# A change to a kernel

A Trainium2 kernel in raw Bass. Each change is traced through the code before it is run; then its result is given, and at the end why.

## The inputs

From the reference program:

~~~python
kernel_name = 'mk_conv_preact_d2_conv_nchw64_r2_238195'
~~~

The reference program's inputs, by name, type and shape:

~~~text
x: float32 [4, 32, 128, 128]
L0_conv_W_in: float32 [255, 32]
L0_conv_W_dw: float32 [85, 1, 3, 3]
L0_conv_fft_weight: float32 [85, 1, 1, 8, 5]
L0_conv_W_out: float32 [32, 85]
L1_conv_W_in: float32 [255, 32]
L1_conv_W_dw: float32 [85, 1, 3, 3]
L1_conv_fft_weight: float32 [85, 1, 1, 8, 5]
L1_conv_W_out: float32 [32, 85]
~~~

## The kernel

This version passes the check below. Parts that the changes do not touch are left out, as marked.

~~~python
from contextlib import ExitStack
import numpy as np
import concourse.bass as bass
import concourse.mybir as mybir
F32 = mybir.dt.float32
F16 = mybir.dt.float16
I32 = mybir.dt.int32
ALU = mybir.AluOpType
ACT = mybir.ActivationFunctionType
AX = mybir.AxisListType
LAYERS = 2
B, C, H, W = 4, 32, 128, 128
HID = 85
P = 8
Q = 4
BW = W // Q
TH, TW = 16, 8
PIX = TH * TW
STRIPS = BW // TW
TPS = H // TH
TPI = STRIPS * TPS
# ... lines 22 to 24 left out
SC = (H + 2) * TW
SW = H * TW
IW = H * BW
GC = Q * HID
# ... lines 29 to 32 left out
SS = XS * WS
EPS = 1e-5
# ... lines 35 to 41 stand in the diff
GROUPS = [((HI, 0, HI), (HI, 1, HI)),
          ((HI, 0, LO), (HI, 1, LO)),
          ((LO, 0, HI), (LO, 1, HI)),
          ((HI, -1, HI), (HI, -1, LO))]
PASSES = [(A, -1), (A, 0), (A, 1), (BB, -1), (BB, 0), (BB, 1), (T, -1)]
NPASS = len(PASSES)
ORDER = (0, 1, -1)
PROJECTIONS = 3
TAPS = 11
PLACED = PROJECTIONS + TAPS
# ... lines 52 to 63 stand in the diff
            return ctx.enter_context(nc.sbuf_tensor(name, shape, dt))
# ... lines 65 to 79 stand in the diff
        wdw = [r[:, 3 * HID:] for r in raw]
        fft = [sb(f"fft{i}", [KH, HID]) for i in range(LAYERS)]
        vh = sb("vh", [128, 9, HID], F16)
        vl = sb("vl", [128, 9, HID], F16)
        wh = sb("wh", [128, 3 * HID], F16)
        wl = sb("wl", [128, 3 * HID], F16)
        amax = sb("amax", [128, LAYERS, 3])
        top = sb("top", [3, LAYERS])
        spread = sb("spread", [3, LAYERS, 3])
# ... lines 89 to 92 left out
        cw = [sb(f"cw{i}", [128, NPASS, HID], F16) for i in range(LAYERS)]
        pw = [sb(f"pw{i}", [128, 2, HID], F16) for i in range(LAYERS)]
        weff = [sb(f"weff{i}", [128, HID]) for i in range(LAYERS)]
        wo = [sb(f"wo{i}", [HID, C]) for i in range(LAYERS)]
        gsc = [sb(f"gsc{i}", [128, 1]) for i in range(LAYERS)]
        osc = [sb(f"osc{i}", [128, 1]) for i in range(LAYERS)]
        st = [sb(f"st{i}", [128, 2 * STRIPS, 6]) for i in range(LAYERS)]
        gathered = sb("gathered", [128, Q, 2 * STRIPS * 6])
        inside = sb("inside", [128, 2])
        mv = sb("mv", [128, len(STATS), 2])
# ... lines 103 to 105 left out
        rstd = sb("rstd", [128, len(STATS)])
        rstd_edge = sb("rstd_edge", [128, len(STATS), 2])
# ... lines 108 to 110 left out
        g = sb("g", [128, 2, GC])
        y32 = sb("y32", [128, 2, GC])
# ... lines 113 to 119 stand in the diff
        ps_u = [bank("ps_u0"), bank("ps_u1")]
        ps_g, ps_z, ps_ft, ps_o = (bank(n) for n in ("ps_g", "ps_z", "ps_ft", "ps_o"))
        s_id = sem("s_id")
        s_basis = sem("s_basis")
        s_fold_in = sem("s_fold_in")
# ... lines 125 to 130 stand in the diff
        s_amax = sem("s_amax")
        s_turned = sem("s_turned")
        s_spread = sem("s_spread")
        s_top = sem("s_top")
# ... lines 135 to 141 stand in the diff
        s_wl = sem("s_wl")
        s_vh = sem("s_vh")
        s_vl = sem("s_vl")
        s_table = sem("s_table")
        s_st = sem("s_st")
        s_sent = sem("s_sent")
        s_gathered = sem("s_gathered")
        s_mv = sem("s_mv")
# ... lines 150 to 155 left out
        s_norm = sem("s_norm")
        s_cleared = sem("s_cleared")
        s_out_edge = sem("s_out_edge")
        s_edge = sem("s_edge")
        s_xn = sem("s_xn")
# ... lines 161 to 167 stand in the diff
        s_z = sem("s_z")
        s_y = sem("s_y")
# ... lines 170 to 176 left out
        s_ft = sem("s_ft")
        s_o = sem("s_o")
        s_res = sem("s_res")
        s_out = [sem(f"s_out{i}") for i in range(2)]
        block = ctx.enter_context(nc.Block())
        def need(eng, semaphore, value):
            if value > 0:
                eng.wait_ge(semaphore, value)
        def steps():
            return range(-LEAD, TILES + DRAIN)
        def live(i, offset):
            return 0 <= i + offset < TILES
        def layer(tile):
            return tile // LT
        def place(strip):
            return strip // (B * STRIPS), strip // STRIPS % B, strip % STRIPS
        def staged(i, parts_of_a_strip):
            if i < 0:
                at = 2 * (i + LEAD)
                return 1, [p for p in parts_of_a_strip.values() if at <= p < at + 2 or i == -1 and p > at]
# ... lines 197 to 232 stand in the diff
            def load_image(b):
                sp.dma_start(x[:, b, :, :].rearrange("p r w -> p (r w)"),
                             x_in[:, b * IW:(b + 1) * IW]).then_inc(s_x[b], 16)
            for k in range(STRIPS):
                rows = H // STRIPS
                sp.dma_start(x[:, 0, rows * k:rows * k + rows, :].rearrange("p r w -> p (r w)"),
                             x_in[:, rows * BW * k:rows * BW * (k + 1)]).then_inc(s_x0[k], 16)
            sp.dma_start(edge[0][:, 0, :, :], edges_in[:, 0, :, :]).then_inc(s_edge_in[0], 16)
            sp.dma_start(bas[:, :, :], basis).then_inc(s_basis, 16)
            sp.dma_start(inv[:, :, :], inverse).then_inc(s_basis, 16)
            for l in range(LAYERS):
                sp.dma_start(wo[l][:, :], w_out[l]).then_inc(s_wo, 16)
# ... lines 245 to 256 stand in the diff
            for strip in (ALL - 2, ALL - 1):
                store(sp, strip)
            for parity in s_out:
                sp.wait_ge(parity, 16 * B * STRIPS // 2)
        @block.tensor
# ... lines 262 to 278 stand in the diff
                at = TW * (1 + TH * (i % TPS) + dy)
                return stack[(i // TPS) % 2][0:rows, kind, q, at:at + PIX]
            def conv(i, q):
                w = cw[layer(i)]
                for m, (kind, dy) in enumerate(PASSES):
                    rows = 3 * C if kind == T else 128
                    mm(ps_s[i % 2][:, HID * q:HID * (q + 1)], pixels(kind, i, q, dy, rows), w[0:rows, m, :],
                       start=(q == 0 and m == 0), stop=False)
            def project(bank, which, i, bands):
                for q in bands:
# ... lines 289 to 310 stand in the diff
                    need(pe, s_f, i - 1)
# ... lines 312 to 325 stand in the diff
                    need(pe, s_gelu, i)
# ... lines 327 to 336 stand in the diff
                    project(ps_u[(i + 3) % 2], 0, i + 3, range(Q)).then_inc(s_u, 1)
                if live(i, 0):
                    project(ps_g, 1, i, range(Q // 2, Q)).then_inc(s_gate, 1)
                    conv(i, 2)
                if live(i, 2):
# ... lines 342 to 347 left out
                    mm(ps_z[:, 0:GC], bas[:, 0, :], ul[:, k, :], start=False, stop=True).then_inc(s_z, 1)
                if live(i, 0):
# ... lines 350 to 352 left out
                    mm(s[:, 0:GC], inv[:, 0, :], yh[:, k, :], start=False, stop=False)
                    mm(s[:, 0:GC], inv[:, 1, :], yh[:, k, :], start=False, stop=False)
                    need(pe, s_yl, i + 1)
                    mm(s[:, 0:GC], inv[:, 0, :], yl[:, k, :], start=False, stop=True).then_inc(s_s, 1)
        @block.scalar
# ... lines 358 to 372 stand in the diff
                return slice(C * group, C * group + C)
            def projection(l, k):
                act.wait_ge(s_wh, l + 1)
# ... lines 376 to 391 stand in the diff
                elif n < PROJECTIONS + 8:
# ... lines 393 to 423 stand in the diff
                    need(act, s_u, i + 4)
                    need(act, s_z, i + 2)
                    nc.scalar.activation(uh[:, k, :], ps_u[k][:, 0:GC], ACT.Copy, scale=US).then_inc(s_uh, 1)
                if live(i, 0):
                    need(act, s_gate, i + 1)
                    need(act, s_f, i - 1)
                    nc.scalar.activation(g[:, i % 2, :], ps_g[:, 0:GC], ACT.Gelu,
                                         scale=gsc[layer(i)][:, 0:1]).then_inc(s_gelu, 1)
                if live(i, 2):
                    need(act, s_y, i + 3)
                    need(act, s_s, i + 1)
                    nc.scalar.activation(yh[:, i % 2, :], y32[:, i % 2, :], ACT.Copy).then_inc(s_yh, 1)
# ... lines 436 to 443 left out
                if 64 <= i < LT - 8 and i % TPS in (0, TPS - 1):
                    placing(1, 2 * (i // TPS - 8) + (i % TPS == TPS - 1))
        @block.gpsimd
        def _(pool):
            nc.gpsimd.memset(power[:, :], -0.5).then_inc(s_power, 1)
            pool.wait_ge(s_power, 1)
# ... lines 450 to 460 stand in the diff
            def root(e):
                pool.wait_ge(s_var, e + 1)
# ... lines 463 to 470 stand in the diff
                if side:
                    dst, src = edge[1][C:128, b, 0, :], out_edge[0:128 - C, 1, :]
                else:
# ... lines 474 to 483 stand in the diff
                    need(pool, s_s, i + 1)
                    need(pool, s_yh, i + 3)
                    nc.gpsimd.tensor_tensor(yl[:, k, :], y32[:, k, :], yh[:, k, :], ALU.subtract).then_inc(s_yl, 1)
                for e, at in GATHER.items():
                    if i == at:
                        send(e)
                    if i == at + READ:
                        gather(e)
# ... lines 492 to 494 left out
                if 0 <= strip < B * STRIPS and strip % STRIPS in (0, STRIPS - 1):
                    b, side = strip // STRIPS, strip % STRIPS // (STRIPS - 1)
# ... lines 497 to 501 left out
        def _(dve):
            links = [0]
            v = nc.vector
            def link(ins):
                links[0] += 1
                ins.then_inc(s_chain, 1)
                dve.wait_ge(s_chain, links[0])
            def maxima(l):
                dve.wait_ge(s_w[l], 32)
                for k, (rows, w) in enumerate(((128, win[l]), (128, wdw[l]), (KH, fft[l][:, :]))):
                    last = v.tensor_reduce(amax[0:rows, l, k:k + 1], w, AX.X, ALU.max, apply_absolute_value=True)
                last.then_inc(s_amax, 1)
            def turned(l):
# ... lines 515 to 521 stand in the diff
                v.tensor_scalar(tops[:, l, 0:1], every[:, 0:1], 1e-30, None, ALU.max)
                link(v.tensor_reduce(tops[:, l, 1:2], every[:, 1:3], AX.X, ALU.max))
                link(v.tensor_scalar(tops[:, l, 1:2], tops[:, l, 1:2], 1e-30, None, ALU.max))
                link(v.tensor_scalar(p2[:, l, :].bitcast(I32), tops[:, l, :].bitcast(I32), 0x7F800000, None,
                                     ALU.bitwise_and))
                link(v.reciprocal(ip2[:, l, :], p2[:, l, :]))
                v.tensor_scalar(gsc[l][:, :], p2[:, l, 0:1], 1.0 / SS, None, ALU.mult)
                v.tensor_scalar(osc[l][:, :], p2[:, l, 0:1], p2[:, l, 1:2], 1.0 / SS, ALU.mult, ALU.mult)
            def scale(l):
                v.tensor_scalar(win[l], win[l], ip2[:, l, 0:1], WS, ALU.mult, ALU.mult).then_inc(s_scaled, 1)
            def merge(l):
                taps = wdw[l].rearrange("p (t o) -> p t o", t=9)
                dve.wait_ge(s_scaled, l + 1)
                v.scalar_tensor_tensor(taps, taps, ip2[:, l, 1:2],
                                       win[l][:, None, 0:HID].broadcast_to([128, 9, HID]),
# ... lines 537 to 575 stand in the diff
            def refine(e):
                dve.wait_ge(s_root, e + 1)
                v.tensor_scalar(nr[:, 1:2], nr[:, 0:1], nr[:, 0:1], ve[:, 0:1], ALU.mult, ALU.mult).then_inc(s_nr1, 1)
            def refine_more(e):
                dve.wait_ge(s_nr1, e + 1)
                v.tensor_scalar(nr[:, 2:3], nr[:, 1:2], -0.5, 1.5, ALU.mult, ALU.add).then_inc(s_nr2, 1)
            def inverse_root(e):
                dve.wait_ge(s_nr2, e + 1)
                v.tensor_scalar(rstd[:, e:e + 1], nr[:, 2:3], nr[:, 0:1], XS, ALU.mult, ALU.mult).then_inc(s_rstd, 1)
# ... lines 585 to 598 stand in the diff
                        dve.wait_ge(s_edge_in[min(b, 1)], 16)
# ... lines 600 to 614 stand in the diff
            for i in range(2):
                v.memset(parts[i][:, :, :, 0:TW], 0.0).then_inc(s_zero, 1)
                v.memset(parts[i][:, :, :, SC - TW:SC], 0.0).then_inc(s_zero, 1)
            for l in range(LAYERS):
# ... lines 619 to 646 stand in the diff
                    need(dve, s_s, i)
# ... lines 648 to 667 stand in the diff
                    if part == 0:
                        norm(strip)
                    else:
                        lo_part(strip, ORDER[part // 2 - 1])
                if live(i, 3):
# ... lines 673 to 675 left out
                    v.scalar_tensor_tensor(ul[:, k, :], ps_u[k][:, 0:GC], US, uh[:, k, :],
                                           ALU.mult, ALU.subtract).then_inc(s_ul, 1)
                if live(i, 2):
                    k = i % 2
                    need(dve, s_z, i + 3)
                    need(dve, s_yl, i + 1)
                    v.tensor_tensor(y32[:, k, :].rearrange("p (q o) -> p q o", q=Q),
# ... lines 683 to 695 stand in the diff
def fourier():
    yy, xx = np.meshgrid(np.arange(P), np.arange(P), indexing="ij")
    comps, sources, seen = [], [], set()
    for kh in range(P):
        for kw in range(P // 2 + 1):
# ... lines 701 to 705 left out
            src = [(kh, kw), mirror] if kw in (0, P // 2) else [(kh, kw)]
# ... lines 707 to 715 left out
def constants():
    basis, sources = fourier()
    full = np.zeros((PIX, PIX))
    for pix in range(PIX):
        r, c = divmod(pix, TW)
        full[pix, (r // P) * P * P:(r // P + 1) * P * P] = basis[(r % P) * P + c]
    full *= BS
    def split(m):
        hi = m.astype(np.float16)
        return hi, (m - hi.astype(np.float64)).astype(np.float16)
    fold = np.zeros((KH, 128), np.float32)
# ... lines 727 to 733 stand in the diff
    from concourse.bass_utils import run_bass_kernel_spmd
    x = np.asarray(inputs["x"]).reshape(B, C, H, Q, BW).transpose(3, 1, 0, 2, 4)
    edges = np.zeros((Q, C, B, 2, H), x.dtype)
    edges[1:, :, :, 0] = x[:-1, ..., -1]
    edges[:-1, :, :, 1] = x[1:, ..., 0]
    arrays = {"x": np.ascontiguousarray(x).reshape(Q * C, B * IW), "edges": edges.reshape(Q * C, B, 2, H)}
    for l in range(LAYERS):
        raw = {k: np.asarray(inputs[f"L{l}_conv_{k}"]) for k in ("W_in", "W_dw", "fft_weight", "W_out")}
        w_in = np.tile(raw["W_in"].T, (Q, 1))
        w_dw = np.broadcast_to(raw["W_dw"].reshape(HID, 9).T.reshape(9 * HID), (Q * C, 9 * HID))
        arrays[f"w_raw{l}"] = np.ascontiguousarray(np.concatenate([w_in, w_dw], 1))
        arrays[f"w_fft{l}"] = np.ascontiguousarray(raw["fft_weight"].reshape(HID, -1).T)
        arrays[f"w_out{l}"] = np.ascontiguousarray(raw["W_out"].T)
    arrays.update(constants())
    nc = bacc.Bacc("TRN2", target_bir_lowering=False, num_devices=1)
    ap = {k: nc.dram_tensor("in_" + k, a.shape, mybir.dt.from_np(a.dtype), kind="ExternalInput").ap()
          for k, a in arrays.items()}
# ... lines 751 to 757 stand in the diff
~~~

## The check

Each version is built for the chip and then run in the instruction-level simulator with its race detector on. The run must end, and the outputs must be finite and agree with the reference within bounds. A version can fail by a data race, a semaphore race, a deadlock, NaN or inf, wrong values, a read of memory that it has not written, or a refusal by the build. The simulator fills memory that was never written with NaN and refuses most reads of bytes that still belong to an earlier tile. The race detector takes semaphore waits and drains, with what follows from them, as order. Queue order serves between TensorE's matmuls and transposes, except in the row-tile case below; on another engine it does not order a compute instruction's write after an earlier compute instruction's read, whatever the distance. It also counts as data races, when nothing orders them, two engines on one PSUM bank and 32-partition quadrant, reads included; two matmuls from different row tiles of one tiling mode into one bank and quadrant; and two Pool instructions in which different Q7 cores both read or both write the same 16 partitions, the cores being counted from each operand's start partition. A wait on an engine's compute instruction covers its earlier compute instructions. Most reads of SBUF or PSUM bytes last written under another tensor's name are refused, padding included.

## Change 1, to the kernel above

~~~diff
--- before.py
+++ after.py
@@ -35,7 +35,8 @@
 HI, LO = 0, 1
 LEAD = 3
 DRAIN = 4
-WARM = 40
+WARM = 24
+OUT = 4
 KH = P * (P // 2 + 1)
 A, BB, T = range(3)
 KINDS = 3
@@ -52,12 +53,13 @@
 PAIRS_HI = [(k, q) for k in (0, 1, 3) for q in range(Q)]
 PAIRS_LO = [(2, q) for q in range(Q)]
 THIRDS = [(k, q) for q in range(Q) for k in range(3)]
-FIRST_LOADS = [(PAIRS_HI[i::3], PAIRS_LO[i::3], THIRDS[i::3]) for i in range(3)]
-STATS = [(0, 0), (0, 1), (0, 2), (1, 0), (0, 3), (1, 1), (1, 2), (1, 3)]
-GATHER = {2: 23, 3: 36, 4: 55, 5: 68, 6: 100, 7: 132}
-GATHER[1] = 0
-READ, AGGREGATE = 2, 5
-def build(nc, x_in, edges_in, w_raw, w_fft, w_out, basis, inverse, eye32, fold, sums, y_out):
+PIECES = ((0, 72), (72, H))
+FIRST_LOADS = [(PAIRS_HI[i::2], PAIRS_LO[i::2], THIRDS[i::2]) for i in range(2)]
+STATS = [(0, 0), (0, 1), (1, 0), (0, 2), (1, 1), (0, 3), (1, 2), (1, 3)]
+GATHER = {1: 8, 2: 36, 3: 40, 4: 68, 5: 72, 6: 100, 7: 132}
+READ, AGGREGATE = 1, 4
+SUMMING = {1: range(8), 2: (21, 23, 25, 29, 31, 33, 37, 39), 3: (53, 55, 57, 61, 63, 65, 69, 71)}
+def build(nc, x_in, edges_in, w_raw, w_fft, w_out, basis, inverse, squares, fold, sums, y_out):
     ctx = ExitStack()
     with ctx:
         def sb(name, shape, dt=F32):
@@ -65,15 +67,19 @@
         def sem(name):
             return ctx.enter_context(nc.semaphore(name))
         x = sb("x", [128, B, H, BW])
-        edge = [sb(f"edge{i}", [128, B, 2, H]) for i in range(LAYERS)]
+        edge1 = sb("edge1", [128, B, 2, H])
         out_edge = sb("out_edge", [128, 2, H])
         xn = sb("xn", [128, H, TW + 2])
         parts = [sb(f"parts{i}", [128, 2, 3, SC], F16) for i in range(2)]
         stack = [sb(f"stack{i}", [128, KINDS, Q, SC], F16) for i in range(2)]
         yo = [sb(f"yo{i}", [128, SW]) for i in range(2)]
+        edge = [yo[0][:, :].rearrange("p (b s h) -> p b s h", b=B, s=2), edge1]
         bas = sb("bas", [128, 2, 128], F16)
         inv = sb("inv", [128, 2, 128], F16)
-        id32 = sb("id32", [128, 128])
+        squares_sb = sb("squares_sb", [128, 2, 128])
+        id32, same = squares_sb[:, 0, :], squares_sb[:, 1, :]
+        own = sb("own", [128, Q])
+        apart = sb("apart", [128, Q, 2 * STRIPS * 6])
         fold_sb = sb("fold_sb", [KH, 128])
         raw = [sb(f"raw{i}", [128, 12 * HID]) for i in range(LAYERS)]
         win = [r[:, 0:3 * HID] for r in raw]
@@ -113,7 +119,7 @@
         yh = sb("yh", [128, 2, GC], F16)
         yl = sb("yl", [128, 2, GC], F16)
         f = sb("f", [128, 2, GC])
-        ft = sb("ft", [HID, 4, Q, 128])
+        ft = sb("ft", [HID, 2 * OUT, Q, 128])
         def bank(name):
             return ctx.enter_context(nc.psum_tensor(name, [128, 512], F32))
         ps_s = [bank("ps_s0"), bank("ps_s1")]
@@ -125,6 +131,8 @@
         s_w = [sem(f"s_w{i}") for i in range(LAYERS)]
         s_wo = sem("s_wo")
         s_x0 = [sem(f"s_x0_{i}") for i in range(STRIPS)]
+        s_apart = sem("s_apart")
+        s_joined = sem("s_joined")
         s_x = [sem(f"s_x{i}") for i in range(B)]
         s_edge_in = [sem(f"s_edge_in{i}") for i in range(2)]
         s_zero = sem("s_zero")
@@ -135,7 +143,8 @@
         s_fold = sem("s_fold")
         s_weff = sem("s_weff")
         s_chain = sem("s_chain")
-        s_ready = sem("s_ready")
+        s_projection = sem("s_projection")
+        s_taps = sem("s_taps")
         s_scaled = sem("s_scaled")
         s_merged = sem("s_merged")
         s_wh = sem("s_wh")
@@ -161,7 +170,8 @@
         s_xh = sem("s_xh")
         s_xl = sem("s_xl")
         s_stk = [[sem(f"s_stk_{kind}{i}") for kind in ("pairs", "thirds")] for i in range(2)]
-        s_first = [[sem(f"s_first_{kind}_{i}") for kind in ("pairs", "thirds")] for i in ("act", "pool")]
+        s_first = [[[sem(f"s_first_{by}_{kind}_{i}") for kind in ("pairs", "thirds")] for by in ("sp", "pool")]
+                   for i in range(len(PIECES))]
         s_u = sem("s_u")
         s_uh = sem("s_uh")
         s_ul = sem("s_ul")
@@ -197,36 +207,55 @@
             strip, at = i // TPS + 2, i % TPS
             return strip, [parts_of_a_strip[at]] if at in parts_of_a_strip and strip < ALL else []
         def norms(strip):
-            return strip + 1 + 2 * (strip // STRIPS) + (1 if strip % STRIPS < STRIPS - 1 else 2)
-        def load_pair(eng, strip, load, loaded):
+            return strip + 3 + 2 * (strip // STRIPS) + (1 if strip % STRIPS < STRIPS - 1 else 2)
+        def splits(strip, n):
+            return len(ORDER) * (strip + 1) + n + 1
+        def load_pair(eng, strip, load, loaded, a=0, z=SC):
             k, q = load
             (part, dx, _), (part2, dx2, _) = GROUPS[k]
-            src = parts[strip % 2][C * q:C * q + C, part, dx + 1:dx2 + 2, :]
+            src = parts[strip % 2][C * q:C * q + C, part, dx + 1:dx2 + 2, a:z]
             if dx2 == dx:
-                src = src.broadcast_to([C, 2, SC])
-            eng.dma_start(stack[strip % 2][C * k:C * k + C, A:BB + 1, q, :], src).then_inc(loaded, 16)
-        def load_third(eng, strip, load, loaded):
+                src = src.broadcast_to([C, 2, z - a])
+            eng.dma_start(stack[strip % 2][C * k:C * k + C, A:BB + 1, q, a:z], src).then_inc(loaded, 16)
+        def load_third(eng, strip, load, loaded, a=0, z=SC):
             k, q = load
-            eng.dma_start(stack[strip % 2][C * k:C * k + C, T, q, 0:SC - TW * k],
-                          parts[strip % 2][C * q:C * q + C, LO, 0, TW * k:SC]).then_inc(loaded, 16)
-        def load_strip(eng, strip, loads, loaded):
-            hi, lo, thirds = loads
+            z = min(z, SC - TW * k)
+            eng.dma_start(stack[strip % 2][C * k:C * k + C, T, q, a:z],
+                          parts[strip % 2][C * q:C * q + C, LO, 0, a + TW * k:z + TW * k]).then_inc(loaded, 16)
+        def load_strip(eng, strip):
             need(eng, s_s, (strip - 1) * TPS)
             for k in (0, 1, 3):
                 _, (_, dx, _) = GROUPS[k]
-                eng.wait_ge(s_xh, 3 * strip + ORDER.index(dx) + 1)
+                eng.wait_ge(s_xh, splits(strip, ORDER.index(dx)))
+                for load in PAIRS_HI:
+                    if load[0] == k:
+                        load_pair(eng, strip, load, s_stk[strip % 2][0])
+            eng.wait_ge(s_xl, splits(strip, ORDER.index(1)))
+            for load in PAIRS_LO:
+                load_pair(eng, strip, load, s_stk[strip % 2][0])
+            eng.wait_ge(s_xl, splits(strip, ORDER.index(-1)))
+            for load in THIRDS:
+                load_third(eng, strip, load, s_stk[strip % 2][1])
+        def load_piece(eng, piece, by):
+            (hi, lo, thirds), loaded = FIRST_LOADS[by], s_first[piece][by]
+            first, last = PIECES[piece]
+            a, z = (TW * (1 + first) if first else 0), (TW * (1 + last) if last < H else SC)
+            before = len(ORDER) * piece
+            for k in (0, 1, 3):
+                _, (_, dx, _) = GROUPS[k]
+                eng.wait_ge(s_xh, before + ORDER.index(dx) + 1)
                 for load in hi:
                     if load[0] == k:
-                        load_pair(eng, strip, load, loaded[0])
-            eng.wait_ge(s_xl, 3 * strip + ORDER.index(1) + 1)
+                        load_pair(eng, 0, load, loaded[0], a, z)
+            eng.wait_ge(s_xl, before + ORDER.index(1) + 1)
             for load in lo:
-                load_pair(eng, strip, load, loaded[0])
-            eng.wait_ge(s_xl, 3 * strip + ORDER.index(-1) + 1)
+                load_pair(eng, 0, load, loaded[0], a, z)
+            eng.wait_ge(s_xl, before + ORDER.index(-1) + 1)
             for load in thirds:
-                load_third(eng, strip, load, loaded[1])
+                load_third(eng, 0, load, loaded[1], a - 2 * TW if a else 0, z - 2 * TW if z < SC else SC)
         def store(sp, strip):
             at = (strip - B * STRIPS) * SW
-            sp.wait_ge(s_res, (strip + 1) * TPS // 2)
+            sp.wait_ge(s_res, (strip + 1) * TPS // OUT)
             sp.dma_start(y_out[:, at:at + SW], yo[strip % 2][:, :]).then_inc(s_out[strip % 2], 16)
         @block.sync
         def _(sp):
@@ -245,12 +274,14 @@
             sp.dma_start(raw[1][:, :], w_raw[1]).then_inc(s_w[1], 16)
             sp.dma_start(fft[1][:, :], w_fft[1]).then_inc(s_w[1], 16)
             load_image(1)
-            load_strip(sp, 0, FIRST_LOADS[0], s_stk[0])
-            sp.dma_start(edge[0][:, 1:B, :, :], edges_in[:, 1:B, :, :]).then_inc(s_edge_in[1], 16)
-            load_image(2)
+            for piece in range(len(PIECES)):
+                load_piece(sp, piece, 0)
             for strip in range(1, ALL):
-                load_strip(sp, strip, (PAIRS_HI, PAIRS_LO, THIRDS), s_stk[strip % 2])
+                load_strip(sp, strip)
                 if strip == 1:
+                    sp.dma_start(edge[0][:, 1:B, :, :], edges_in[:, 1:B, :, :]).then_inc(s_edge_in[1], 16)
+                    load_image(2)
+                if strip == 4:
                     load_image(3)
                 if strip >= B * STRIPS + 2:
                     store(sp, strip - 2)
@@ -262,17 +293,25 @@
         def _(pe):
             mm = nc.tensor.matmul
             pe.wait_ge(s_id, 16)
-            for l in range(LAYERS):
+            def weights(l):
                 pe.wait_ge(s_amax, l + 1)
-                nc.tensor.transpose(ps_g[0:3, 128 * l:128 * l + 128], amax[:, l, :], id32[:, :]).then_inc(s_turned, 1)
+                nc.tensor.transpose(ps_g[0:3, 128 * l:128 * l + 128], amax[:, l, :], id32).then_inc(s_turned, 1)
                 if l == 0:
                     pe.wait_ge(s_fold_in, 16)
                 mm(ps_u[l][:, 0:HID], fold_sb[:, :], fft[l][:, :], start=True, stop=True).then_inc(s_fold, 1)
+            def spread_out(l):
                 pe.wait_ge(s_spread, l + 1)
                 mm(ps_z[:, 4 * l:4 * l + 3], ones[:, :], spread[:, l, :], start=True, stop=True).then_inc(s_top, 1)
+            weights(0)
+            pe.wait_ge(s_apart, 1)
+            mm(ps_o[:, 0:Q * 2 * STRIPS * 6], same, apart[:, :, :].rearrange("p q n -> p (q n)"),
+               start=True, stop=True).then_inc(s_joined, 1)
+            spread_out(0)
+            weights(1)
+            spread_out(1)
             pe.wait_ge(s_basis, 32)
             pe.wait_ge(s_wo, 16 * LAYERS)
-            pe.wait_ge(s_xh, len(ORDER))
+            pe.wait_ge(s_xl, len(ORDER))
             for k in range(WARM):
                 mm(ps_ft[:, 0:256], bas[:, 0, :], inv[:, :, :].rearrange("p a n -> p (a n)"), start=True, stop=True)
             def pixels(kind, i, q, dy, rows=128):
@@ -289,22 +328,25 @@
                     t = mm(bank[:, HID * q:HID * (q + 1)], pixels(A, i, q, 0), pw[layer(i)][:, which, :],
                            start=(q == 0), stop=(q == Q - 1))
                 return t
-            def stacks_loaded(strip, kind):
+            def stacks_loaded(tile, kind):
                 def count(loads):
                     return 16 * (len(loads[0] + loads[1]), len(loads[2]))[kind]
-                usual = count((PAIRS_HI, PAIRS_LO, THIRDS))
-                less = 0 if strip % 2 else usual - count(FIRST_LOADS[0])
-                pe.wait_ge(s_stk[strip % 2][kind], (strip // 2 + 1) * usual - less)
+                strip = tile // TPS
                 if strip == 0:
-                    for k in (1, 2):
-                        pe.wait_ge(s_first[k - 1][kind], count(FIRST_LOADS[k]))
+                    for by in range(2):
+                        pe.wait_ge(s_first[tile // (TPS // 2)][by][kind], count(FIRST_LOADS[by]))
+                else:
+                    pe.wait_ge(s_stk[strip % 2][kind], (strip + 1) // 2 * count((PAIRS_HI, PAIRS_LO, THIRDS)))
+            def begins(tile):
+                return tile % TPS == 0 or tile == TPS // 2
             for i in steps():
                 if live(i, 0):
                     need(pe, s_f, i - 1)
-                    if i % TPS == 0:
-                        stacks_loaded(i // TPS, 1)
+                    if begins(i):
+                        stacks_loaded(i, 1)
                     if i % LT == 0:
-                        pe.wait_ge(s_ready, PLACED * (layer(i) + 1))
+                        pe.wait_ge(s_projection, PROJECTIONS * (layer(i) + 1))
+                        pe.wait_ge(s_taps, TAPS * (layer(i) + 1))
                     conv(i, 0)
                 if live(i, -2):
                     k = i % 2
@@ -312,14 +354,15 @@
                     need(pe, s_ft, i - 2)
                     for q in range(Q):
                         t = nc.tensor.transpose(ps_ft[0:HID, q * 128:(q + 1) * 128],
-                                                f[:, k, HID * q:HID * (q + 1)], id32[:, :])
+                                                f[:, k, HID * q:HID * (q + 1)], id32)
                     t.then_inc(s_ftp, 1)
-                if live(i, -4) and i % 2 == 0:
-                    k = (i - 4) % 4
-                    need(pe, s_ft, i - 2)
-                    need(pe, s_res, (i - 4) // 2)
+                if live(i, -6) and i % OUT == 2:
+                    tile = i - 6
+                    k = tile % (2 * OUT)
+                    need(pe, s_ft, tile + OUT)
+                    need(pe, s_res, tile // OUT)
                     for q in range(Q):
-                        o = mm(ps_o[C * q:C * q + C, 0:256], wo[layer(i - 4)][:, :], ft[:, k:k + 2, q, :],
+                        o = mm(ps_o[C * q:C * q + C, :], wo[layer(tile)][:, :], ft[:, k:k + OUT, q, :],
                                start=True, stop=True)
                     o.then_inc(s_o, 1)
                 if live(i, 0):
@@ -327,10 +370,10 @@
                     project(ps_g, 1, i, range(Q // 2))
                     conv(i, 1)
                 if live(i, 3):
-                    if (i + 3) % TPS == 0:
-                        stacks_loaded((i + 3) // TPS, 0)
+                    if begins(i + 3):
+                        stacks_loaded(i + 3, 0)
                     if (i + 3) % LT == 0:
-                        pe.wait_ge(s_ready, PLACED * layer(i + 3) + PROJECTIONS)
+                        pe.wait_ge(s_projection, PROJECTIONS * (layer(i + 3) + 1))
                         pe.wait_ge(s_weff, LAYERS)
                     need(pe, s_uh, i + 2)
                     need(pe, s_ul, i + 2)
@@ -358,15 +401,16 @@
         def _(act):
             act.dma_start(raw[0][:, :], w_raw[0]).then_inc(s_w[0], 16)
             act.dma_start(fft[0][:, :], w_fft[0]).then_inc(s_w[0], 16)
-            act.dma_start(id32[:, :], eye32).then_inc(s_id, 16)
+            act.dma_start(squares_sb[:, :, :], squares).then_inc(s_id, 16)
             act.dma_start(fold_sb[:, :], fold).then_inc(s_fold_in, 16)
             def hi_of_projection(l):
                 act.wait_ge(s_scaled, l + 1)
-                need(act, s_ready, PLACED * l)
+                need(act, s_projection, PROJECTIONS * l)
                 need(act, s_wl, l)
                 nc.scalar.activation(wh[:, :], win[l], ACT.Copy).then_inc(s_wh, 1)
             def hi_of_taps(l):
                 act.wait_ge(s_merged, l + 1)
+                need(act, s_taps, TAPS * l)
                 need(act, s_vl, l)
                 nc.scalar.activation(vh[:, :, :].rearrange("p t o -> p (t o)"), wdw[l], ACT.Copy).then_inc(s_vh, 1)
             def rows(group):
@@ -376,16 +420,16 @@
                 act.wait_ge(s_wl, l + 1)
                 w = (wh, wl, wh)[k]
                 nc.scalar.activation(pw[l][rows(k), :, :], w[rows(k), HID:3 * HID].rearrange("p (a o) -> p a o", a=2),
-                                     ACT.Copy).then_inc(s_ready, 1)
+                                     ACT.Copy).then_inc(s_projection, 1)
             def taps(l, kind, k):
                 act.wait_ge(s_vh, l + 1)
                 act.wait_ge(s_vl, l + 1)
                 _, dx, part = GROUPS[k][kind]
                 nc.scalar.activation(cw[l][rows(k), 3 * kind:3 * kind + 3, :], (vh, vl)[part][rows(k), dx + 1::3, :],
-                                     ACT.Copy).then_inc(s_ready, 1)
+                                     ACT.Copy).then_inc(s_taps, 1)
             def third(l, k):
                 act.wait_ge(s_vh, l + 1)
-                nc.scalar.activation(cw[l][rows(k), 6, :], vh[rows(k), 3 * k, :], ACT.Copy).then_inc(s_ready, 1)
+                nc.scalar.activation(cw[l][rows(k), 6, :], vh[rows(k), 3 * k, :], ACT.Copy).then_inc(s_taps, 1)
             def placing(l, n):
                 if n < PROJECTIONS:
                     projection(l, n)
@@ -393,31 +437,36 @@
                     taps(l, (n - PROJECTIONS) // 4, (n - PROJECTIONS) % 4)
                 else:
                     third(l, n - PROJECTIONS - 8)
+            def hi(strip, dx, rows):
+                nc.scalar.activation(
+                    parts[strip % 2][:, HI, 1 + dx, TW:TW + SW].rearrange("p (r w) -> p r w", w=TW)[:, rows],
+                    xn[:, rows, 1 + dx:1 + dx + TW], ACT.Copy).then_inc(s_xh, 1)
             def hi_part(strip, dx):
                 act.wait_ge(s_xn, norms(strip))
                 if dx == ORDER[0]:
                     need(act, s_s, (strip - 2) * TPS + 1)
-                nc.scalar.activation(
-                    parts[strip % 2][:, HI, 1 + dx, TW:TW + SW].rearrange("p (r w) -> p r w", w=TW),
-                    xn[:, :, 1 + dx:1 + dx + TW], ACT.Copy).then_inc(s_xh, 1)
+                hi(strip, dx, slice(0, H))
+            def hi_piece(piece):
+                act.wait_ge(s_xn, 2 * piece + 2)
+                for dx in ORDER:
+                    hi(0, dx, slice(*PIECES[piece]))
             act.wait_ge(s_table, 1)
             nc.scalar.activation(table[:, :], table[:, :], ACT.Gelu)
             act.wait_ge(s_zero, 4 + LAYERS)
+            hi_piece(0)
             hi_of_projection(0)
             hi_of_taps(0)
-            for n in range(PLACED):
+            hi_piece(1)
+            for n in (*range(PROJECTIONS), *range(PLACED - 3, PLACED)):
                 placing(0, n)
-            for dx in ORDER:
-                hi_part(0, dx)
-            load_strip(act, 0, FIRST_LOADS[1], s_first[0])
             for i in steps():
                 if i < 0:
                     for part in staged(i, {1: 1, 3: 3, 5: 5})[1]:
                         hi_part(1, ORDER[part // 2])
                 if live(i, -2):
                     need(act, s_ftp, i - 1)
-                    need(act, s_o, (i - 6) // 2 + 1)
-                    nc.scalar.activation(ft[:, (i - 2) % 4, :, :].rearrange("p q n -> p (q n)"), ps_ft[0:HID, 0:Q * 128],
+                    need(act, s_o, (i - 2 - 2 * OUT) // OUT + 1)
+                    nc.scalar.activation(ft[:, (i - 2) % (2 * OUT), :, :].rearrange("p q n -> p (q n)"), ps_ft[0:HID, 0:Q * 128],
                                          ACT.Copy).then_inc(s_ft, 1)
                 if live(i, 3):
                     k = (i + 3) % 2
@@ -450,11 +499,11 @@
             nc.gpsimd.memset(edge[1][:, :, :, :], 0.0).then_inc(s_cleared, 1)
             def send(e):
                 l, b = STATS[e]
-                pool.wait_ge(s_st, e + 1)
+                pool.wait_ge(s_st, e)
                 pool.dma_start(sums[e], st[l][:, :, :].rearrange("p a b -> p (a b)")).then_inc(s_sent, 16)
             def gather(e):
-                pool.wait_ge(s_sent, 16 * (e + 1))
-                need(pool, s_mv, e)
+                pool.wait_ge(s_sent, 16 * e)
+                pool.wait_ge(s_mv, e)
                 for q in range(Q):
                     pool.dma_start(gathered[C * q:C * q + C, :, :],
                                    sums[e].rearrange("(q c) n -> c q n", q=Q)).then_inc(s_gathered, 16)
@@ -463,8 +512,8 @@
                 nc.gpsimd.tensor_tensor(nr[:, 0:1], ve[:, :], power[:, :], ALU.pow).then_inc(s_root, 1)
             def edge_out(b, side):
                 strip = STRIPS * b + (STRIPS - 1) * side
-                pool.wait_ge(s_res, (strip + 1) * TPS // 2)
-                need(pool, s_edge, 16 * (2 * b + side - 1))
+                pool.wait_ge(s_res, (strip + 1) * TPS // OUT)
+                need(pool, s_edge, 16 * (2 * b + side))
                 nc.gpsimd.tensor_copy(out_edge[:, side, :], x[:, b, :, (BW - 1) * side]).then_inc(s_out_edge, 1)
             def edge_across(b, side):
                 pool.wait_ge(s_out_edge, 2 * b + side + 1)
@@ -474,10 +523,9 @@
                     pool.wait_ge(s_cleared, 1)
                     dst, src = edge[1][0:128 - C, b, 1, :], out_edge[C:128, 0, :]
                 pool.dma_start(dst, src).then_inc(s_edge, 16)
-            send(0)
-            gather(0)
             root(0)
-            load_strip(pool, 0, FIRST_LOADS[2], s_first[1])
+            for piece in range(len(PIECES)):
+                load_piece(pool, piece, 1)
             for i in steps():
                 if live(i, 2):
                     k = i % 2
@@ -515,7 +563,7 @@
                 dve.wait_ge(s_turned, l + 1)
                 link(v.tensor_reduce(top[:, l:l + 1], ps_g[0:3, 128 * l:128 * l + 128], AX.X, ALU.max))
                 dve.wait_ge(s_id, 16)
-                v.tensor_scalar(spread[:, l, :], id32[0:3, 0:3], top[:, l:l + 1], None, ALU.mult).then_inc(s_spread, 1)
+                v.tensor_scalar(spread[:, l, :], squares_sb[0:3, 0, 0:3], top[:, l:l + 1], None, ALU.mult).then_inc(s_spread, 1)
             def scales(l):
                 dve.wait_ge(s_top, l + 1)
                 every = ps_z[:, 4 * l:4 * l + 3]
@@ -537,39 +585,60 @@
                                        ALU.mult, ALU.mult).then_inc(s_merged, 1)
             def lo_of_projection(l):
                 dve.wait_ge(s_wh, l + 1)
-                need(dve, s_ready, PLACED * l)
+                need(dve, s_projection, PROJECTIONS * l)
                 v.tensor_tensor(wl[:, :], win[l], wh[:, :], ALU.subtract).then_inc(s_wl, 1)
             def lo_of_taps(l):
                 dve.wait_ge(s_vh, l + 1)
+                need(dve, s_taps, TAPS * l)
                 v.tensor_tensor(vl[:, :, :], wdw[l].rearrange("p (t o) -> p t o", t=9), vh[:, :, :],
                                 ALU.subtract).then_inc(s_vl, 1)
             def spectrum(l):
                 dve.wait_ge(s_fold, l + 1)
                 v.tensor_scalar(weff[l][:, :], ps_u[l][:, 0:HID], ip2[:, l, 1:2], 1.0 / (BS * BS * US),
                                 ALU.mult, ALU.mult).then_inc(s_weff, 1)
+            def first_taps():
+                dve.wait_ge(s_vl, 1)
+                for kind in (A, BB):
+                    for k in range(4):
+                        _, dx, part = GROUPS[k][kind]
+                        v.tensor_copy(cw[0][C * k:C * k + C, 3 * kind:3 * kind + 3, :],
+                                      (vh, vl)[part][C * k:C * k + C, dx + 1::3, :]).then_inc(s_taps, 1)
             def image_stats(b, n):
                 rows = H // (2 * STRIPS)
-                e = STATS.index((0, b))
                 if b == 0:
                     dve.wait_ge(s_x0[n // 2], 16)
                 elif n == 0:
                     dve.wait_ge(s_x[b], 16)
-                    dve.wait_ge(s_sent, 16 * (STATS.index((0, b - 1)) + 1))
+                    if b == 1:
+                        dve.wait_ge(s_apart, 1)
+                    else:
+                        dve.wait_ge(s_sent, 16 * STATS.index((0, b - 1)))
                 last = v.bn_stats(st[0][:, n, :], x[:, b, rows * n:rows * n + rows, :].rearrange("p r w -> p (r w)"))
                 if n == 2 * STRIPS - 1:
-                    last.then_inc(s_st, 1)
+                    if b == 0:
+                        link(last)
+                    else:
+                        last.then_inc(s_st, 1)
+            def part_bands():
+                v.tensor_tensor(apart[:, :, :],
+                                st[0][:, :, :].rearrange("p a b -> p (a b)")[:, None, :].broadcast_to([128, Q, 2 * STRIPS * 6]),
+                                own[:, :, None].broadcast_to([128, Q, 2 * STRIPS * 6]), ALU.mult).then_inc(s_apart, 1)
             def strip_stats(strip):
                 _, b, k = place(strip)
                 if k == 0 and b > 0:
-                    dve.wait_ge(s_sent, 16 * (STATS.index((1, b - 1)) + 1))
+                    dve.wait_ge(s_sent, 16 * STATS.index((1, b - 1)))
                 for h in range(2):
                     row = H // 2 * h
                     last = v.bn_stats(st[1][:, 2 * k + h, :], x[:, b, row:row + H // 2, TW * k:TW * k + TW])
                 if k == STRIPS - 1:
                     last.then_inc(s_st, 1)
             def aggregate(e):
-                dve.wait_ge(s_gathered, 16 * Q * (e + 1))
-                v.bn_aggr(mv[:, e, :], gathered[:, :, :].rearrange("p a b -> p (a b)")).then_inc(s_mv, 1)
+                if e == 0:
+                    dve.wait_ge(s_joined, 1)
+                    v.bn_aggr(mv[:, 0, :], ps_o[:, 0:Q * 2 * STRIPS * 6]).then_inc(s_mv, 1)
+                else:
+                    dve.wait_ge(s_gathered, 16 * Q * e)
+                    v.bn_aggr(mv[:, e, :], gathered[:, :, :].rearrange("p a b -> p (a b)")).then_inc(s_mv, 1)
             def variance(e):
                 dve.wait_ge(s_mv, e + 1)
                 v.tensor_scalar(ve[:, :], mv[:, e, 1:2], EPS, None, ALU.add).then_inc(s_var, 1)
@@ -585,14 +654,12 @@
             def edge_root(e):
                 dve.wait_ge(s_rstd, e + 1)
                 v.tensor_scalar(rstd_edge[:, e, :], inside[:, :], rstd[:, e:e + 1], None, ALU.mult).then_inc(s_norm, 1)
-            NORMALIZING = [aggregate, variance, refine, refine_more, inverse_root, edge_root]
-            def norm(strip):
+            NORMALIZING = [(aggregate,), (variance,), (refine, refine_more), (inverse_root, edge_root)]
+            def normalize(strip, rows):
                 l, b, k = place(strip)
                 e = STATS.index((l, b))
-                dve.wait_ge(s_norm, e + 1)
-                need(dve, s_xl, 3 * strip)
                 left, right = (1 if k == 0 else 0), TW + (1 if k == STRIPS - 1 else 2)
-                v.tensor_scalar(xn[:, :, left:right], x[:, b, :, TW * k + left - 1:TW * k + right - 1],
+                v.tensor_scalar(xn[:, rows, left:right], x[:, b, rows, TW * k + left - 1:TW * k + right - 1],
                                 mv[:, e, 0:1], rstd[:, e:e + 1], ALU.subtract, ALU.mult).then_inc(s_xn, 1)
                 if k in (0, STRIPS - 1):
                     if l == 0:
@@ -600,15 +667,30 @@
                     else:
                         dve.wait_ge(s_edge, 16 * 2 * (b + 1))
                     side = 0 if k == 0 else 1
-                    v.tensor_scalar(xn[:, :, (TW + 1) * side], edge[l][:, b, side, :],
+                    v.tensor_scalar(xn[:, rows, (TW + 1) * side], edge[l][:, b, side, rows],
                                     mv[:, e, 0:1], rstd_edge[:, e, side:side + 1],
                                     ALU.subtract, ALU.mult).then_inc(s_xn, 1)
+            def norm(strip):
+                l, b, _ = place(strip)
+                dve.wait_ge(s_norm, STATS.index((l, b)) + 1)
+                dve.wait_ge(s_xl, splits(strip - 1, len(ORDER) - 1))
+                normalize(strip, slice(0, H))
+            def norm_piece(piece):
+                dve.wait_ge(s_norm, 1)
+                normalize(0, slice(*PIECES[piece]))
+            def lo(strip, dx, rows):
+                part = parts[strip % 2][:, :, 1 + dx, TW:TW + SW].rearrange("p a (r w) -> p a r w", w=TW)
+                v.tensor_tensor(part[:, LO, rows], xn[:, rows, 1 + dx:1 + dx + TW], part[:, HI, rows],
+                                ALU.subtract).then_inc(s_xl, 1)
             def lo_part(strip, dx):
                 dve.wait_ge(s_xn, norms(strip))
-                dve.wait_ge(s_xh, 3 * strip + ORDER.index(dx) + 1)
-                part = parts[strip % 2][:, :, 1 + dx, TW:TW + SW].rearrange("p a (r w) -> p a r w", w=TW)
-                v.tensor_tensor(part[:, LO], xn[:, :, 1 + dx:1 + dx + TW], part[:, HI],
-                                ALU.subtract).then_inc(s_xl, 1)
+                dve.wait_ge(s_xh, splits(strip, ORDER.index(dx)))
+                lo(strip, dx, slice(0, H))
+            def lo_piece(piece):
+                dve.wait_ge(s_xn, 2 * piece + 2)
+                for dx in ORDER:
+                    dve.wait_ge(s_xh, len(ORDER) * piece + ORDER.index(dx) + 1)
+                    lo(0, dx, slice(*PIECES[piece]))
             v.memset(table[:, :], 0.0).then_inc(s_table, 1)
             v.memset(ones[:, :], 1.0)
             link(v.memset(amax[:, :, :], 0.0))
@@ -619,28 +701,39 @@
                 v.memset(pw[l][:, :, :], 0.0).then_inc(s_zero, 1)
             link(v.memset(inside[:, :], 1.0))
             v.memset(inside[0:C, 0:1], 0.0)
-            link(v.memset(inside[128 - C:128, 1:2], 0.0))
+            v.memset(inside[128 - C:128, 1:2], 0.0)
+            link(v.memset(own[:, :], 0.0))
+            for q in range(Q):
+                last = v.memset(own[C * q:C * q + C, q:q + 1], 1.0)
+            link(last)
+            for n in range(4):
+                image_stats(0, n)
             maxima(0)
-            for n, between in enumerate((None, None, lambda: turned(0), None, lambda: scales(0), lambda: scale(0),
-                                         None, None)):
-                if between:
-                    between()
+            for n in range(4, 2 * STRIPS):
                 image_stats(0, n)
+            part_bands()
+            turned(0)
+            aggregate(0)
+            variance(0)
+            scales(0)
+            refine(0)
+            refine_more(0)
+            inverse_root(0)
+            edge_root(0)
+            norm_piece(0)
+            scale(0)
             merge(0)
-            spectrum(0)
+            lo_piece(0)
+            norm_piece(1)
             lo_of_projection(0)
             lo_of_taps(0)
+            lo_piece(1)
+            first_taps()
+            spectrum(0)
             maxima(1)
             turned(1)
             scales(1)
             spectrum(1)
-            for piece in NORMALIZING:
-                piece(0)
-            norm(0)
-            for dx in ORDER:
-                lo_part(0, dx)
-            for n in range(2 * STRIPS):
-                image_stats(1, n)
             for i in steps():
                 if live(i, -1):
                     k = (i - 1) % 2
@@ -648,20 +741,20 @@
                     need(dve, s_gelu, i)
                     need(dve, s_ftp, i - 2)
                     v.tensor_tensor(f[:, k, :], ps_s[k][:, 0:GC], g[:, k, :], ALU.mult).then_inc(s_f, 1)
-                if live(i, -5) and i % 2 == 1:
-                    tile = i - 5
+                if live(i, -7) and i % OUT == 3:
+                    tile = i - 7
                     l, b, k = place(tile // TPS)
                     row = TH * (tile % TPS)
-                    need(dve, s_o, tile // 2 + 1)
+                    need(dve, s_o, tile // OUT + 1)
                     if l == LAYERS - 1 and tile % TPS == 0:
                         need(dve, s_out[k % 2], 16 * ((tile // TPS - B * STRIPS) // 2))
-                    xv = x[:, b, row:row + 2 * TH, TW * k:TW * k + TW]
-                    staging = yo[k % 2][:, TW * row:TW * (row + 2 * TH)].rearrange("p (r w) -> p r w", w=TW)
+                    xv = x[:, b, row:row + OUT * TH, TW * k:TW * k + TW]
+                    staging = yo[k % 2][:, TW * row:TW * (row + OUT * TH)].rearrange("p (r w) -> p r w", w=TW)
                     v.scalar_tensor_tensor(xv if l + 1 < LAYERS else staging,
-                                           ps_o[:, 0:256].rearrange("p (r w) -> p r w", w=TW),
+                                           ps_o[:, :].rearrange("p (r w) -> p r w", w=TW),
                                            osc[l][:, 0:1], xv, ALU.mult, ALU.add).then_inc(s_res, 1)
                     if l + 1 < LAYERS and i % TPS == 3:
-                        dve.wait_ge(s_res, tile // 2 + 1)
+                        dve.wait_ge(s_res, tile // OUT + 1)
                         strip_stats(tile // TPS)
                 strip, mine = staged(i, {0: 0, 2: 2, 4: 4, 6: 6})
                 for part in mine:
@@ -683,13 +776,13 @@
                                     ps_z[:, 0:GC].rearrange("p (q o) -> p q o", q=Q),
                                     weff[layer(i + 2)][:, None, :].broadcast_to([128, Q, HID]),
                                     ALU.mult).then_inc(s_y, 1)
-                for b in (2, 3):
-                    at = i - TPI * (b - 2)
-                    if at in (1, 5, 7, 9, 13, 15, 17, 21):
-                        image_stats(b, (1, 5, 7, 9, 13, 15, 17, 21).index(at))
+                for b, beside in SUMMING.items():
+                    if i in beside:
+                        image_stats(b, beside.index(i))
                 for e, at in GATHER.items():
                     if 0 <= i - at - AGGREGATE < len(NORMALIZING):
-                        NORMALIZING[i - at - AGGREGATE](e)
+                        for piece in NORMALIZING[i - at - AGGREGATE]:
+                            piece(e)
                 for piece, at in ((scale, 39), (merge, 47), (lo_of_projection, 55), (lo_of_taps, 63)):
                     if i == at:
                         piece(1)
@@ -727,7 +820,7 @@
     for k, src in enumerate(sources):
         for kh, kw in src:
             fold[kh * (P // 2 + 1) + kw, [k, P * P + k]] += 1.0 / len(src)
-    return {"basis": np.stack(split(full), 1), "inverse": np.stack(split(full.T), 1), "eye32": np.eye(128, dtype=np.float32),
+    return {"basis": np.stack(split(full), 1), "inverse": np.stack(split(full.T), 1), "squares": np.stack([np.eye(128), np.tile(np.eye(C), (Q, Q))], 1).astype(np.float32),
             "fold": fold}
 def kernel(**inputs):
     import concourse.bacc as bacc
@@ -751,7 +844,7 @@
     y = nc.dram_tensor("out_y", (Q * C, B * IW), F32, kind="ExternalOutput").ap()
     sums = [nc.dram_tensor(f"sums{e}", (128, 2 * STRIPS * 6), F32, kind="Internal").ap() for e in range(len(STATS))]
     per_layer = [[ap[f"{k}{l}"] for l in range(LAYERS)] for k in ("w_raw", "w_fft", "w_out")]
-    build(nc, ap["x"], ap["edges"], *per_layer, ap["basis"], ap["inverse"], ap["eye32"], ap["fold"], sums, y)
+    build(nc, ap["x"], ap["edges"], *per_layer, ap["basis"], ap["inverse"], ap["squares"], ap["fold"], sums, y)
     got = run_bass_kernel_spmd(nc, [{"in_" + k: a for k, a in arrays.items()}], core_ids=[0])
     y = got.results[0]["out_y"].reshape(Q, C, B, STRIPS, H, TW)
     return np.ascontiguousarray(y.transpose(2, 1, 4, 0, 3, 5)).reshape(B, C, H, W)
~~~

### Trace

1. The diff, hunk by hunk.
 - Constants: WARM 24, OUT=4, PIECES, a two-way FIRST_LOADS, a new STATS order, GATHER, READ/AGGREGATE and SUMMING.
 - `edge[0]` becomes a view of `yo[0]`. New SBUF: `squares_sb` (for `id32`, `same`), `own`, `apart`. `ft` gets 8 slots.
 - Semaphores: `s_apart`, `s_joined`; `s_ready` splits into `s_projection` and `s_taps`; `s_first` is per piece.
 - Strip 0 is cut at row 72 (`load_piece`, `hi_piece`, `norm_piece`, `lo_piece`), and `norms` and `splits` are recounted.
 - Image 0's statistics go through a matmul into `ps_o`.
 - The output matmul takes 4 tiles (512 columns).
 - `first_taps` moves 8 copies to DVE. Pool's gather counts and `edge_out` shift. NORMALIZING is grouped.

2. Space. `ft` grows by 8192 B, `squares_sb` by 512, `apart` by 768, `own` by 16; `edge0` frees 4096. Large items: x 65536, edge1 4096, out_edge 1024, xn 5120, parts 24960, stack 49920, yo 8192, bas/inv/squares/fold 2560, own/apart 784, raw 8160, fft 680, vh/vl/wh/wl 4080, cw/pw/weff/wo 3996, gathered/st 1152, g/y32/f 8160, yh/yl 2720, ft 16384. These total 207524. Unprinted uh/ul in fp16 would add 2720 and `ones` 512, giving about 210756, plus small columns. The Trainium skill's SBUF page leaves 224−16 KiB = 212992. About 2 KB remain; the unprinted declarations keep this from being exact.

3. Does the alias hold? `yo[0]` has 1024 floats, and 4·2·128 = 1024. Edges are read by layer-0 norms, the last being norm(15) at i=104. The first `yo[0]` write is tile 128's at i=135. DVE has waited `s_edge_in[1]` for the DMA and `s_xn` (in `lo_part`) for the reads. Both names view one tensor.

4. Image 0 statistics. `apart[p,q,n]=st[p,n]*own[p,q]`, and `same` is eye(32) tiled 4×4, so output partition 32r+c, column (q,n), is st[32q+c,n]: the gather's layout. `own` is fully memset, then four starts at 0/32/64/96 are set, then `link(last)`; `st` is linked too. 192 fp32 columns fit the bank, and VectorE may read it. The next PE write to `ps_o` is at i=6 with `need(pe, s_res, 0)`, which waits for nothing. Is DVE's read ordered before it? `pe.wait_ge(s_xl, 3)` is met by lo_piece(0), which follows aggregate(0). Closed.

5. Startup cycles. PE: weights(0) → `s_apart` → join → spread_out(0) → weights(1). DVE: maxima(0), stats, part_bands, turned(0) (needs weights(0)), aggregate(0) (join), scales(0) (spread). root(0) on Pool waits only for variance(0). ACT: hi_piece(0) needs s_xn 2, then s_scaled and s_merged, which DVE gives before lo_piece(0); hi_piece(1) needs s_xn 4, given after lo_piece(0), whose s_xh 1..3 exist. No cycle. Transpose(1) into `ps_g` waits s_amax 2, after turned(0)'s read; spread_out(1) into `ps_z` waits s_spread 2, after scales(0).

6. Piece bounds. Piece 0 pairs cover 0:584, exactly the pad plus 72 rows. Thirds cover 0:568 and read up to 568+16=584. Piece 1 begins at 584 and 568. Tile 3 with dy=1 reads 400:528, inside piece 0; its T pass reads 384:512. Tile 4 waits on `s_first[1]`: kind 0 at i=1, kind 1 at i=4. Per issuer there are 6+2 pairs (128) and 6 thirds (96), matching `count`.

7. Can strip 2 overwrite `parts[0]` before piece 1's DMAs read it? `hi_part(2)` waits only `s_xn` and `s_s` ≥ 1, and tile 0 proves piece 0 alone. However ACT at i=1 first runs `need(act, s_u, i + 4)`, that is 5, and PE's project of tile 4 follows `stacks_loaded(4, 0)`. All pair loads are then complete. The steady-state hi_part call is in unprinted lines, seemingly after that wait. Thirds read LO plane 0, rewritten by part 6 at i=6; DVE there has `need(dve, s_s, i)`=6, behind PE's kind-1 wait at i=4. LO planes 1 and 2 are read only by pair loads, and DVE waits for ACT's `s_xh`.

8. Counts. s_xn: strip 0 gives 4, norms(0)=4, norms(1)=5, norms(3)=4+4=8, agreeing. splits(1,0)=7 after 6 increments. norm(1) waits s_xl 6. `s_stk`: strips 1,2,3,4 give 1,1,2,2, right with strip 0 absent from it.

9. `s_taps` has two incrementing engines: 3 thirds on ACT and 8 copies on DVE. Can a wait for 11 be met by others? Layer-1 taps start at i≥64 and hi_of_taps(1) itself waits 11, so only the full set meets it. That also protects `vh` and `vl` for first_taps.

10. Statistics order. s_st increments: (0,1) i=7, (1,0) i=35, (0,2) i=39, (1,1) i=67, (0,3) i=71, (1,2) i=99, (1,3) i=131. These match e=1..7 and GATHER 8,36,40,68,72,100,132. edge_root(e) falls at at+7: e=1 at 15 before norm(4) at 16; e=3 at 47 before norm(8) at 48; e=5 at 79 before norm(12) at 80. e=2 runs 40..43, e=3 44..47, so `ve` and `nr` do not overlap. st reuse: strip 4 at i=43 waits s_sent 32; image 3 at i=53 waits 48, both already sent. Root's call is unprinted; a Pool iteration up to at+6 can still be reached, as DVE issues y before NORMALIZING.

11. Output groups. Tile = i−6 is a multiple of 4, slot 0 or 4; s_ft tile+4 is reached at ACT i=tile+5. ACT overwriting slot of j=8 waits s_o 1; j=7 gives 0. The last group 252 runs at PE i=258, residual at 259, within steps ending at 259. Residual covers 64 rows, `i % TPS == 3` picks the second half, s_res is 2 per strip, and `store` and `edge_out` use the same count. The four column tiles use separate quadrants with one row span; 512 fp32 columns are one bank.

12. Late loads: edges 1:B and image 2 follow load_strip(1), needed at i=16 and 21; image 3 follows load_strip(4), which waits s_s 24, needed at i=53. `edge_out` now waits for all earlier crossings; their calls are unprinted but lie strips apart.

13. Forecast: no fault is found. The riskiest new access is the rewrite of `parts[0]` under piece 1's loads, closed by `need(act, s_u, i + 4)` with `stacks_loaded(i + 3, 0)`. The SBUF margin of about 2 KB is the remaining doubt. The version should pass.

Verdict before the run: it passes the check (chance of passing: 82 in 100).

### Result

The version passed the check. It also gave the right result on a Trainium2 chip.

## Why change 1 passed

A near version failed with a semaphore race:

~~~text
SemaphoreRace: Pool (I-20185) waits for semaphore $148 s_edge >= 96, which can be met by Pool (I-20079) (incremented it to 96) and also by Pool (I-20111) (incremented it to 112): on hardware the wait may pass after either.
~~~

From that version to this one:

~~~diff
--- before.py
+++ after.py
@@ -514,5 +514,5 @@
                 strip = STRIPS * b + (STRIPS - 1) * side
                 pool.wait_ge(s_res, (strip + 1) * TPS // OUT)
-                need(pool, s_edge, 16 * (2 * b + side - 1))
+                need(pool, s_edge, 16 * (2 * b + side))
                 nc.gpsimd.tensor_copy(out_edge[:, side, :], x[:, b, :, (BW - 1) * side]).then_inc(s_out_edge, 1)
             def edge_across(b, side):
~~~

The place that could most easily have broken is `edge_out`. It overwrites `out_edge[:, side, :]`, which an earlier crossing DMA reads, and every crossing increments the one semaphore `s_edge`.

The near version waited for `16 * (2 * b + side - 1)`. The message's 96 fits b=3, side=1. Those six increments are meant to end with (2,1), the last reader of that side. But (3,0), I-20111, had also been issued and takes the count to 112, so either could meet the wait.

The passing line, `need(pool, s_edge, 16 * (2 * b + side))`, asks for 112 there. That is every crossing issued before it, if the left-out calls go in order; (3,1) is issued only after its own `edge_out` and cannot help.

The deciding rule is in the message: a wait must not be one that an increment it does not count can also meet, unless that increment is ordered after the wait or after the increments it counts. The DMA skill page gives the chip side: two DMAs in flight sharing a semaphore can fill a count before the earlier has landed. By that page the near version could do harm on a chip; it was not run there.

The kernel before the change has the `- 1` line too and passes. The lines that call `edge_out` and `edge_across` are left out, so what protected it is not shown.

The trace in hindsight. The forecast was right, with the real risk only brushed. Steps 3 to 11 carried it: the `yo[0]` alias, the piece bounds, the split semaphores and the recounted waits all agree with the code. Step 12 saw that `edge_out` "now waits for all earlier crossings" but did not ask which increments could meet the wait, nor compute 96 against 112 for b=3, side=1. Its "lie strips apart" rests on left-out calls. Steps 2, 7 and 10 also lean on unprinted declarations or calls. The result settles the doubt about the SBUF margin: the build had room.

To carry over. When one semaphore counts several DMAs that can be in flight together, check that each wait asks for all increments issued before it, except those ordered after the ones it counts, not only up to the DMA whose buffer is reused.
